# A change to a kernel

A Trainium2 kernel in raw Bass. Each change is traced through the code before it is run; then its result is given, and at the end why.

## The inputs

The reference program's inputs, by name, type and shape:

~~~text
L0_attn_a_x: float32 [16, 256, 128]
L0_attn_a_Wq: float32 [128, 128]
L0_attn_a_bq: float32 [128]
L0_attn_a_Wk: float32 [128, 128]
L0_attn_a_bk: float32 [128]
L0_attn_a_Wv: float32 [128, 128]
L0_attn_a_bv: float32 [128]
L0_attn_b_w_tor: float32 [128, 128]
L0_attn_b_b_tor: float32 [128]
L0_attn_b_in_proj_w: float32 [384, 128]
L0_attn_b_in_proj_b: float32 [384]
L0_attn_b_out_w: float32 [128, 128]
L0_attn_b_out_b: float32 [128]
L0_ffn_Wr: float32 [128, 8]
L0_ffn_Wg: float32 [8, 128, 512]
L0_ffn_Wu: float32 [8, 128, 512]
L0_ffn_Wd: float32 [8, 512, 128]
~~~

## The kernel

This version passes the check below. Parts that the changes do not touch are left out, as marked.

~~~python
from contextlib import ExitStack
import numpy as np
import concourse.bass as bass
from concourse import mybir
F32 = mybir.dt.float32
F32R = mybir.dt.float32r
BF16 = mybir.dt.bfloat16
I32 = mybir.dt.int32
U32 = mybir.dt.uint32
ALU = mybir.AluOpType
ACT = mybir.ActivationFunctionType
X = mybir.AxisListType.X
P = 128
ROWS, POSITIONS, D = 16, 256, 128
TOKENS = ROWS * POSITIONS
TILES = TOKENS // P
HEADS, HD = 16, 8
SCALE = 1.0 / float(np.sqrt(np.float32(HD)))
EPS = 1e-5
BATCH = 4
TB = BATCH * P
QUADS = TILES // BATCH
PAIRS = TILES // 2
# ... lines 24 to 27 left out
STEPS = 72
BEHIND = 3
SPARE = STEPS - TOPK * TOKENS // P
REGION_ROWS = EXPERTS * REGION + SPARE * P
C_IDENT, C_UPPER, C_BIAS, C_EYE, C_EXPERT, C_BASE, C_STEP, C_ROOT, C_TOKEN, C_TAIL, C_HEAD, C_END = (int(x) for x in np.cumsum(
# ... lines 33 to 81 left out
    def sb(name, shape, dt=F32):
        return ctx.enter_context(nc.sbuf_tensor(name, shape, dt))
# ... lines 84 to 93 left out
    k.ident = k.const[:, C_IDENT:C_UPPER]
# ... lines 95 to 111 left out
def setup(k, d):
    nc = k.nc
    weighed, loaded, staged, folded, bias_there, bias_spread, bias_folded, cleared, evened, summed, parted = (
# ... lines 115 to 118 left out
    with ExitStack() as ctx:
        sb = lambda name, shape: ctx.enter_context(nc.sbuf_tensor(f"setup_{name}", shape, F32))
# ... lines 121 to 126 left out
        even = sb("even", [P, P])
# ... lines 128 to 213 left out
def make_table(k, dve, r, ps):
# ... lines 215 to 227 left out
    steps = k.const[:, C_STEP:C_ROOT]
# ... lines 229 to 241 left out
def counted(k, tag, *names):
    return [k.sem(f"{tag}_{x}") for x in names]
def first_layer(k, d):
    nc = k.nc
    tag = "la"
    BLK = 64
# ... lines 248 to 264 stand in the diff
    with ExitStack() as ctx:
        sb = lambda name, shape, dt=F32: ctx.enter_context(nc.sbuf_tensor(f"{tag}_{name}", shape, dt))
        two = lambda name, shape, dt=F32: [sb(f"{name}{u}", shape, dt) for u in range(2)]
        stats, mom, root_in, rstd, nmr = (two(x, s) for x, s in (
# ... lines 269 to 272 left out
        x2T = sb("x2T", [P, TB])
        xT, qT = two("xT", [P, TB]), sb("qT", [P, TB])
        kz = two("kz", [P, 4, TB])
        stand = two("stand", [P, BATCH, 2, 8, 2 * (HD + 1)])
# ... lines 277 to 283 stand in the diff
        top = two("top", [P, BATCH, 8])
        index = sb("index", [P, BATCH, 8], U32)
        hot = two("hot", [P, BATCH, TOPK, EXPERTS])
        both = two("both", [P, BATCH + 1, EXPERTS], BF16)
        spot = sb("spot", [P, BATCH, TOPK, EXPERTS])
        place = sb("place", [P, TILES, TOPK], U32)
        less, rise, total = (two(x, [P, BATCH]) for x in ("less", "rise", "total"))
# ... lines 291 to 297 stand in the diff
        block = ctx.enter_context(nc.Block())
        @block.sync
        def _(sp):
# ... lines 301 to 304 left out
            def keep(c):
                sp.wait_ge(summed, 2 * c + 2)
# ... lines 307 to 327 left out
        def _(pool):
# ... lines 329 to 332 left out
            def root1(c):
# ... lines 334 to 355 left out
            def residual(p):
                pool.wait_ge(divided, p + 1)
                tile = k.stream[:, 2 * p:2 * p + 2, 0:D]
                nc.gpsimd.tensor_tensor(tile, mix[p % 2][:, :, :], tile, ALU.add).then_inc(summed, 1)
# ... lines 360 to 364 left out
            def dispatch(t):
                if t % BATCH == 0:
                    pool.wait_ge(placed, t // BATCH + 1)
# ... lines 368 to 396 stand in the diff
                    pe.wait_ge(flat_copied, 8 * (c - 2) + 7)
                for t in range(BATCH):
                    last = nc.tensor.transpose(psP[0][:, t * P:(t + 1) * P], norm[:, t, :], k.ident)
                last.then_inc(turned, 1)
            def project_k(c):
                pe.wait_ge(copied, c + 1)
                if c >= 1:
                    pe.wait_ge(v_out, c)
                nc.tensor.matmul(psX[:, :], k.wqk[0][:, 1, :], xT[c % 2][:, :], start=True, stop=True).then_inc(k_ready, 1)
            def project_q(c):
                pe.wait_ge(k_out, c + 1)
                nc.tensor.matmul(psX[:, :], k.wqk[0][:, 0, :], xT[c % 2][:, :], start=True, stop=True).then_inc(q_ready, 1)
            def project_v(c):
# ... lines 410 to 414 left out
                for tb in range(2 * BATCH):
                    for cls in range(2):
                        last = nc.tensor.matmul(
                            psX[BLK * cls:BLK * (cls + 1), tb * 64:(tb + 1) * 64], xT[c % 2][:, tb * BLK:(tb + 1) * BLK],
                            k.wv[0][:, cls * 64:(cls + 1) * 64], start=False, stop=tb == 2 * BATCH - 1, tile_position=(0, BLK * cls))
                last.then_inc(v_ready, 1)
# ... lines 421 to 433 stand in the diff
                last.then_inc(logits, 1)
# ... lines 435 to 441 stand in the diff
                nc.tensor.matmul(out, k.ones[:, :], both[u][:, BATCH, :].unsqueeze(1).to_broadcast(wide), start=False, stop=False)
                for t in range(BATCH - 1):
# ... lines 444 to 447 left out
            def score(p, gp):
# ... lines 449 to 451 left out
                if p >= 1:
                    pe.wait_ge(shifted, 2 * (p - 1) + gp + 1)
                for t in range(2):
                    for b in range(2):
                        at = slice((p % 2 * 2 + t) * P + b * BLK, (p % 2 * 2 + t) * P + (b + 1) * BLK)
# ... lines 457 to 462 left out
                last.then_inc(scored, 1)
            def turn(p, gp, w):
                unit = 4 * p + 2 * gp + w
                pe.wait_ge(risen, 2 * p + gp + 1)
                if unit >= 2:
                    pe.wait_ge(flat_copied, unit - 1)
                c = p // 2
                if gp == 0 and w == 0 and p % 2 == 0:
# ... lines 471 to 479 stand in the diff
                last.then_inc(flat, 1)
            def mixing(p):
                c = p // 2
                pe.wait_ge(flat_copied, 4 * p + 4)
                pe.wait_ge(v_out, c + 1)
                if p >= 1:
# ... lines 486 to 543 stand in the diff
                for cls in range(2):
                    last = nc.vector.memset(stand[u][BLK * cls:BLK * (cls + 1), :, :, :, cls * (HD + 1) + HD], 1.0)
            last.then_inc(cleared, 1)
# ... lines 547 to 558 left out
            def measure2(c):
                u = c % 2
                dve.wait_ge(summed, 2 * c + 2)
# ... lines 562 to 570 left out
            def peak(p, gp):
                dve.wait_ge(scored, 2 * p + gp + 1)
                nc.vector.tensor_reduce(most[gp][:, :], psS[gp][:, :].rearrange("p (h k) -> p h k", k=BLK), X, ALU.max)\
                    .then_inc(peaked, 1)
            def shift(p, gp):
                dve.wait_ge(peaked, 2 * p + gp + 1)
                if p >= 2:
                    dve.wait_ge(flat, 4 * (p - 2) + 2 * gp + 2)
                nc.vector.tensor_tensor(prob[p % 2][:, gp, :].rearrange("p (h k) -> p h k", k=BLK),
# ... lines 580 to 587 stand in the diff
                if p >= 2:
                    dve.wait_ge(summed, p - 1)
                nc.vector.tensor_tensor(mix[p % 2][:, :, :].rearrange("p t (i g e) -> p (t i) g e", g=2, e=HD), out[:, :, :, 0:HD],
                                        inverse.unsqueeze(3).to_broadcast([P, 16, 2, HD]), ALU.mult).then_inc(divided, 1)
            def take(c):
                dve.wait_ge(logits, c + 1)
                dve.wait_ge(rooted2, c + 1)
                scale = k.stream[:, c * BATCH:(c + 1) * BATCH, D + 4:D + 5]
                nc.vector.tensor_tensor(logit[:, :, :], psP[1][:, 0:BATCH * EXPERTS].rearrange("p (t e) -> p t e", e=EXPERTS),
                                        scale.to_broadcast([P, BATCH, EXPERTS]), ALU.mult).then_inc(taken, 1)
            def route(c):
# ... lines 599 to 604 left out
                nc.vector.tensor_tensor(less[u][:, :], top[u][:, :, 1], top[u][:, :, 0], ALU.subtract).then_inc(gap, 1)
# ... lines 606 to 625 left out
            def spot_ranks(c):
                u = c % 2
                dve.wait_ge(ranked, c + 1)
                rank = psP[1][:, 0:BATCH * EXPERTS].rearrange("p (t e) -> p t e", e=EXPERTS)
                nc.vector.tensor_tensor(spot[:, :, :, :], hot[u][:, :, :, :],
                                        rank.unsqueeze(2).to_broadcast([P, BATCH, TOPK, EXPERTS]), ALU.mult).then_inc(spotted, 1)
            def find_places(c):
                u = c % 2
                dve.wait_ge(weighed, 3 * c + 3)
                nc.vector.scalar_tensor_tensor(k.stream[:, c * BATCH:(c + 1) * BATCH, D + 3], rise[u][:, :], -1.0,
                                               k.stream[:, c * BATCH:(c + 1) * BATCH, D + 2], ALU.add, ALU.mult)
                dve.wait_ge(spotted, c + 1)
                with nc.allow_low_precision(reason="one term of each sum is not zero, a whole number"):
                    nc.vector.tensor_reduce(place[:, c * BATCH:(c + 1) * BATCH, :], spot[:, :, :, :], X, ALU.add)\
                        .then_inc(placed, 1)
            def weigh(c):
                u = c % 2
                dve.wait_ge(risen2, c + 1)
                nc.vector.tensor_scalar(total[u][:, :], rise[u][:, :], 1.0, None, ALU.add).then_inc(weighed, 1)
                dve.wait_ge(weighed, 3 * c + 1)
                nc.vector.reciprocal(total[u][:, :], total[u][:, :]).then_inc(weighed, 1)
# ... lines 647 to 671 stand in the diff
                    measure1(c + 2)
                if not even and 0 <= c - 1 < QUADS:
# ... lines 674 to 676 left out
        def _(act):
# ... lines 678 to 704 left out
            def out_v(c):
                act.wait_ge(v_ready, c + 1)
                if c >= 2:
                    act.wait_ge(mixed, 2 * (c - 1))
# ... lines 709 to 714 left out
            def out_x2T(c):
                act.wait_ge(turned2, c + 1)
                if c >= 1:
                    act.wait_ge(logits, c)
                nc.scalar.activation(x2T[:, :], psP[1], ACT.Copy).then_inc(copied2, 1)
            def rise_up(p, gp):
                act.wait_ge(shifted, 2 * p + gp + 1)
                nc.scalar.activation(prob[p % 2][:, gp, :], prob[p % 2][:, gp, :], ACT.Exp).then_inc(risen, 1)
            def out_flat(p, gp, w):
                act.wait_ge(flat, 4 * p + 2 * gp + w + 1)
# ... lines 725 to 735 stand in the diff
            def weight_high(s):
# ... lines 737 to 748 stand in the diff
                    normalise1(c + 2)
# ... lines 750 to 759 stand in the diff
                    rise_up(p, 1)
                if even and 0 <= c + 1 < QUADS:
# ... lines 762 to 764 left out
                if here:
                    out_flat(p, 1, 0)
# ... lines 767 to 774 stand in the diff
    BLK = 32
# ... lines 776 to 786 stand in the diff
        "indexed", "hot", "picked", "seen", "ranked", "spotted", "placed", "gap", "risen2", "weighed")
    sent, tails, totals, table_sem = counted(k, tag, "sent", "tails", "totals", "table")
    kept_loaded = counted(k, tag, *(f"kept{c}" for c in range(QUADS)))
    outs_loaded = counted(k, tag, "outs0", "outs1")
    psS = k.wide[0:2]
    psP, psO, psX = k.bank[4:6], k.bank[6], k.bank[7]
    with ExitStack() as ctx:
        sb = lambda name, shape, dt=F32: ctx.enter_context(nc.sbuf_tensor(f"{tag}_{name}", shape, dt))
        two = lambda name, shape, dt=F32: [sb(f"{name}{u}", shape, dt) for u in range(2)]
# ... lines 796 to 804 left out
        kz = two("kz", [P, 4, TB])
        stand = two("stand", [P, BATCH, 4, 4, 4 * (HD + 1)])
        prob = sb("prob", [P, 2, 2 * TB])
# ... lines 808 to 816 stand in the diff
        index = sb("index", [P, BATCH, 8], U32)
        hot = two("hot", [P, BATCH, TOPK, EXPERTS])
        both = two("both", [P, BATCH + 1, EXPERTS], BF16)
        spot = sb("spot", [P, BATCH, TOPK, EXPERTS])
        place = sb("place", [P, TILES, TOPK], U32)
# ... lines 822 to 828 stand in the diff
        block = ctx.enter_context(nc.Block())
        def probT(c, gp, w):
            if w == 0:
                return (probT00, probT10)[gp]
            return probT11 if gp else probT01[c % 2]
        @block.sync
        def _(sp):
            def fetch_outs(c):
                if c >= 2:
                    sp.wait_ge(joined, c - 1)
# ... lines 839 to 850 left out
        def _(pool):
# ... lines 852 to 855 left out
            def root1(c):
# ... lines 857 to 893 left out
                    dispatch((c - 4) * BATCH)
                    dispatch((c - 4) * BATCH + 1)
# ... lines 896 to 902 stand in the diff
                    pe.wait_ge(flat_copied, 4 * (c - 3) + 3)
# ... lines 904 to 908 left out
            def project_k(c):
                pe.wait_ge(copied, c + 1)
                if c >= 6:
                    pe.wait_ge(spotted, c - 5)
                elif c >= 2:
                    pe.wait_ge(v_out, c - 1)
                elif c == 1:
                    pe.wait_ge(q_out, 1)
                nc.tensor.matmul(psX[:, :], k.wqk[1][:, 1, :], xT[c % 2][:, :], start=True, stop=True).then_inc(k_ready, 1)
            def project_q(c):
                pe.wait_ge(k_out, c + 1)
                nc.tensor.matmul(psX[:, :], k.wqk[1][:, 0, :], xT[c % 2][:, :], start=True, stop=True).then_inc(q_ready, 1)
# ... lines 921 to 930 left out
            def turn_x2(c):
                pe.wait_ge(summed, c + 1)
                pe.wait_ge(flat_copied, min(4 * (c + 2) + 4, 4 * QUADS))
                if c >= QUADS - 2:
                    pe.wait_ge(taken, c)
                for t in range(BATCH):
                    last = nc.tensor.transpose(psP[1][:, t * P:(t + 1) * P], k.stream[:, c * BATCH + t, 0:D], k.ident)
                last.then_inc(turned2, 1)
            def route_logits(c):
                pe.wait_ge(copied2, c + 1)
                for t in range(BATCH):
                    last = nc.tensor.matmul(psP[1][:, t * EXPERTS:(t + 1) * EXPERTS], x2T[:, t * P:(t + 1) * P], k.wr[:, :],
                                            start=True, stop=True)
                last.then_inc(logits, 1)
# ... lines 945 to 959 left out
            def score(c, gp):
# ... lines 961 to 970 left out
                for t in range(BATCH):
                    for b in range(4):
                        at = slice(t * P + b * BLK, t * P + (b + 1) * BLK)
# ... lines 974 to 980 left out
            def turn(c, gp, w):
# ... lines 982 to 987 left out
                elif gp == 0:
                    if c >= 3:
                        pe.wait_ge(taken, c - 2)
                    elif c >= 1:
                        pe.wait_ge(flat_copied, 4 * c)
                elif w == 0:
                    if c >= 2:
                        pe.wait_ge(summed, c - 1)
                    else:
                        pe.wait_ge(flat_copied, 4 * c + 1)
                else:
                    pe.wait_ge(flat_copied, 4 * c + 2)
                for i in range(4):
                    at = i // 2 * 512 + (2 * w + i % 2) * P
                    last = nc.tensor.transpose(psP[w][:, i * P:(i + 1) * P], prob[:, gp, at:at + P], k.ident)
                last.then_inc(flat, 1)
            def mixing(c, w):
                o = 2 * c + w
                pe.wait_ge(flat_copied, 4 * c + 4)
                pe.wait_ge(v_out, c + 1)
                if o >= 1:
# ... lines 1009 to 1035 stand in the diff
                nc.tensor.matmul(psP[0].rearrange("p (t c) -> p t c", c=D), k.ones[:, :],
                                 k.offset[1][:, :].unsqueeze(1).to_broadcast([P, BATCH, D]), start=True, stop=False)
                for t in range(BATCH):
                    last = nc.tensor.matmul(psP[0][:, t * P:(t + 1) * P], mixT[:, t * P:(t + 1) * P], k.wout[:, :],
                                            start=False, stop=t == BATCH - 1)
# ... lines 1041 to 1054 stand in the diff
                if 0 <= c + 2 < QUADS:
                    project_k(c + 2)
# ... lines 1057 to 1076 stand in the diff
                    turn_x(c + 3)
                if 0 <= c - 2 < QUADS:
                    turn_x2(c - 2)
            pe.wait_ge(spotted, QUADS)
            pe.wait_ge(seen_there, QUADS)
# ... lines 1082 to 1088 stand in the diff
                for j in range(4):
                    last = nc.vector.memset(stand[u][BLK * j:BLK * (j + 1), :, :, :, j * (HD + 1) + HD], 1.0)
            last.then_inc(cleared, 1)
            number = k.const[:, C_EXPERT:C_BASE]
            def join(c):
# ... lines 1094 to 1096 left out
                nc.vector.tensor_tensor(tile, kept[:, c, :, :], outs[c % 2][:, :, 0:D], ALU.add).then_inc(half_joined, 1)
                dve.wait_ge(half_joined, c + 1)
                nc.vector.tensor_tensor(tile, tile, outs[c % 2][:, :, D:2 * D], ALU.add).then_inc(joined, 1)
            def measure1(c):
                u = c % 2
                dve.wait_ge(joined, c + 1)
# ... lines 1103 to 1123 left out
            def peak(c, gp):
                dve.wait_ge(scored, 2 * c + gp + 1)
                nc.vector.tensor_reduce(most[gp][:, :], psS[gp][:, :].rearrange("p (h k) -> p h k", k=BLK), X, ALU.max)\
                    .then_inc(peaked, 1)
            def shift(c, gp):
                dve.wait_ge(peaked, 2 * c + gp + 1)
                if c >= 1:
                    dve.wait_ge(flat, 4 * (c - 1) + 2 * gp + 2)
                nc.vector.tensor_tensor(prob[:, gp, :].rearrange("p (h k) -> p h k", k=BLK),
                                        psS[gp][:, :].rearrange("p (h k) -> p h k", k=BLK),
                                        most[gp][:, :].unsqueeze(2).to_broadcast([P, 2 * HEADS, BLK]), ALU.subtract)\
# ... lines 1135 to 1148 stand in the diff
                dve.wait_ge(mapped, c + 1)
                tile = k.stream[:, c * BATCH:(c + 1) * BATCH, 0:D]
                nc.vector.tensor_tensor(tile, psP[0].rearrange("p (t c) -> p t c", c=D), tile, ALU.add).then_inc(summed, 1)
            def take(c):
                dve.wait_ge(logits, c + 1)
                dve.wait_ge(rooted2, c + 1)
                scale = k.stream[:, c * BATCH:(c + 1) * BATCH, D + 4:D + 5]
                nc.vector.tensor_tensor(logit[:, :, :], psP[1][:, 0:BATCH * EXPERTS].rearrange("p (t e) -> p t e", e=EXPERTS),
                                        scale.to_broadcast([P, BATCH, EXPERTS]), ALU.mult).then_inc(taken, 1)
            def route(c):
# ... lines 1159 to 1164 left out
                nc.vector.tensor_tensor(less[u][:, :], top[u][:, :, 1], top[u][:, :, 0], ALU.subtract).then_inc(gap, 1)
# ... lines 1166 to 1185 left out
            def spot_ranks(c):
                u = c % 2
                dve.wait_ge(ranked, c + 1)
                rank = psX[:, 0:BATCH * EXPERTS].rearrange("p (t e) -> p t e", e=EXPERTS)
                nc.vector.tensor_tensor(spot[:, :, :, :], hot[u][:, :, :, :],
                                        rank.unsqueeze(2).to_broadcast([P, BATCH, TOPK, EXPERTS]), ALU.mult).then_inc(spotted, 1)
            def find_places(c):
                u = c % 2
                dve.wait_ge(weighed, 3 * c + 3)
                nc.vector.scalar_tensor_tensor(k.stream[:, c * BATCH:(c + 1) * BATCH, D + 3], rise[u][:, :], -1.0,
                                               k.stream[:, c * BATCH:(c + 1) * BATCH, D + 2], ALU.add, ALU.mult)
                dve.wait_ge(spotted, c + 1)
                with nc.allow_low_precision(reason="one term of each sum is not zero, a whole number"):
                    nc.vector.tensor_reduce(place[:, c * BATCH:(c + 1) * BATCH, :], spot[:, :, :, :], X, ALU.add)\
                        .then_inc(placed, 1)
            def weigh(c):
                u = c % 2
                dve.wait_ge(risen2, c + 1)
                nc.vector.tensor_scalar(total[u][:, :], rise[u][:, :], 1.0, None, ALU.add).then_inc(weighed, 1)
                dve.wait_ge(weighed, 3 * c + 1)
                nc.vector.reciprocal(total[u][:, :], total[u][:, :]).then_inc(weighed, 1)
                dve.wait_ge(weighed, 3 * c + 2)
                nc.vector.tensor_scalar(k.stream[:, c * BATCH:(c + 1) * BATCH, D + 2], total[u][:, :], DEPTH_SCALE, None, ALU.mult)\
                    .then_inc(weighed, 1)
            for c in range(-4, QUADS + 5):
                here = 0 <= c < QUADS
                if here:
                    peak(c, 0)
# ... lines 1214 to 1230 stand in the diff
                    route(c - 3)
# ... lines 1232 to 1239 stand in the diff
        @block.scalar
        def _(act):
# ... lines 1242 to 1250 left out
            def out_xT(c):
# ... lines 1252 to 1254 left out
                nc.scalar.activation(xT[c % 2][:, :], psP[0], ACT.Copy).then_inc(copied, 1)
# ... lines 1256 to 1278 left out
            def out_x2T(c):
                act.wait_ge(turned2, c + 1)
                if c >= 1:
                    act.wait_ge(logits, c)
                nc.scalar.activation(x2T[:, :], psP[1], ACT.Copy).then_inc(copied2, 1)
            def out_back(c):
                act.wait_ge(back, c + 1)
                if c >= 1:
                    act.wait_ge(mapped, c)
                nc.scalar.activation(mixT[:, :], psP[0], ACT.Copy).then_inc(back_copied, 1)
            def rise_up(c, gp):
                act.wait_ge(shifted, 2 * c + gp + 1)
                nc.scalar.activation(prob[:, gp, :], prob[:, gp, :], ACT.Exp).then_inc(risen, 1)
            def out_flat(c, gp, w):
                act.wait_ge(flat, 4 * c + 2 * gp + w + 1)
                if c >= 1 and w == 0 and gp == 0:
                    act.wait_ge(mixed, 2 * c - 1)
# ... lines 1296 to 1320 stand in the diff
                    out_k(c + 2)
                if 0 <= c - 2 < QUADS:
# ... lines 1323 to 1335 stand in the diff
                    out_v(c + 1)
                if 0 <= c + 3 < QUADS:
# ... lines 1338 to 1340 left out
def experts(k, d, layer):
# ... lines 1342 to 1347 left out
    placed, weighed, normed = sem("placed"), sem("weighed"), sem("normed")
# ... lines 1349 to 1352 left out
    with ExitStack() as ctx:
        sb = lambda name, shape, dt=F32: ctx.enter_context(nc.sbuf_tensor(f"moe_{tag}_{name}", shape, dt))
# ... lines 1355 to 1468 left out
        def _(dve):
# ... lines 1470 to 1475 left out
            def find_places(n, s):
# ... lines 1477 to 1485 left out
            def weigh(n, s):
                v = s % 4
                placed.wait(dve, n)
                nc.vector.tensor_tensor(weight[v][:, :], other[v][:, :], rows[v][:, D + 2:D + 3], ALU.add).then_inc(weighed.sem, 1)
# ... lines 1490 to 1510 left out
def combine(k, d):
    nc = k.nc
    half_joined, joined = k.sem("join_half"), k.sem("join_joined")
# ... lines 1514 to 1599 left out
~~~

## The check

Each version is built for the chip and then run in the instruction-level simulator with its race detector on. The run must end, and the outputs must be finite and agree with the reference within bounds. A version can fail by a data race, a semaphore race, a deadlock, NaN or inf, wrong values, a read of memory that it has not written, or a refusal by the build. The simulator fills memory that was never written with NaN and refuses most reads of bytes that still belong to an earlier tile.

## Change 1, to the kernel above

~~~diff
--- before.py
+++ after.py
@@ -248,17 +248,16 @@
     (stat, moments, rooted, part_rooted, normed, turned, copied, q_ready, q_out, k_ready, k_out, v_ready, v_out) = counted(
         k, tag, "stat", "moments", "rooted", "part_rooted", "normed", "turned", "copied", "q_ready", "q_out", "k_ready",
         "k_out", "v_ready", "v_out")
-    scored, peaked, shifted, risen, flat, flat_copied, mixed, mixed_copied, flipped, inverted, divided, summed = counted(
-        k, tag, "scored", "peaked", "shifted", "risen", "flat", "flat_copied", "mixed", "mixed_copied", "flipped",
-        "inverted", "divided", "summed")
+    scored, peaked, shifted, risen, flat, flat_copied, mixed, inverted, divided, summed = counted(
+        k, tag, "scored", "peaked", "shifted", "risen", "flat", "flat_copied", "mixed", "inverted", "divided", "summed")
     (stat2, moments2, rooted2, part_rooted2, normed2, turned2, copied2, logits, taken, topped, indexed, hot_there, picked,
      seen_there, ranked, spotted, placed) = counted(
         k, tag, "stat2", "moments2", "rooted2", "part_rooted2", "normed2", "turned2", "copied2", "logits", "taken", "topped",
         "indexed", "hot", "picked", "seen", "ranked", "spotted", "placed")
     (staged0, staged1, staged2, staged3, weights_high, weights_low, wd_loaded, sent, kept, tails, totals, table_sem, gap, risen2, cleared,
-     o_cleared, weighed) = counted(
+     weighed) = counted(
         k, tag, "staged0", "staged1", "staged2", "staged3", "weights_high", "weights_low", "wd_loaded", "sent", "kept", "tails", "totals", "table",
-        "gap", "risen2", "cleared", "o_cleared", "weighed")
+        "gap", "risen2", "cleared", "weighed")
     staged = (staged0, staged1, staged2, staged3)
     psS = k.wide[0:2]
     psP, psO, psX = k.bank[4:6], k.bank[6], k.bank[7]
@@ -277,7 +276,7 @@
         prob = two("prob", [P, 2, 2 * TB])
         probT = [[[sb(f"probT{u}{gp}{w}", [P, TB]) for w in range(2)] for gp in range(2)] for u in range(2)]
         most = two("most", [P, HEADS])
-        side = sb("side", [P, TB])
+        steps = sb("steps", [P, STEPS])
         inv = sb("inv", [P, 2 * HEADS])
         mix = two("mix", [P, 2, D])
         logit = sb("logit", [P, BATCH, EXPERTS])
@@ -291,7 +290,7 @@
         stage = [sb(f"stage{u}", [P, HIDDEN]) for u in range(4)]
         r = Kernel()
         r.totals, r.table_sem = totals, table_sem
-        r.row_f, r.capped = side[:, 0:STEPS], side[0:1, TB // 2:TB // 2 + STEPS + 2 * BEHIND]
+        r.row_f, r.capped = steps[:, 0:STEPS], sb("capped", [1, STEPS + 2 * BEHIND])[:, :]
         r.count_i, r.tiles_i = sb("count_i", [P, EXPERTS], I32), sb("tiles_i", [P, EXPERTS], I32)
         r.tiles_f, r.upto, r.jump = (sb(x, [P, EXPERTS]) for x in ("tiles_f", "upto", "jump"))
         r.past = prob[0][:, 0, 0:STEPS * EXPERTS].rearrange("p (s e) -> p s e", e=EXPERTS)
@@ -368,29 +367,28 @@
                 for j in range(TOPK):
                     pool.indirect_dma_start(d.routed[:, :], bass.IndirectOffsetOnAxis(ap=place[:, t, j:j + 1], axis=0),
                                             k.stream[:, t, :], None).then_inc(sent, 16)
-            for p in range(-4, 2 * QUADS + 6):
+            for p in range(-4, 2 * QUADS + 8):
                 c = p // 2
+                if 0 <= p - 2 < PAIRS:
+                    residual(p - 2)
                 if p % 2 == 0 and 0 <= c - 2 < QUADS:
                     root2(c - 2)
-                if 0 <= p - 2 < PAIRS:
-                    residual(p - 2)
-                if p % 2:
-                    for t in range((c - 2) * BATCH, (c - 2) * BATCH + 2):
+                if p % 2 == 0:
+                    for t in range((c - 3) * BATCH, (c - 3) * BATCH + 2):
                         if 0 <= t < TILES:
                             dispatch(t)
+                    if 0 <= c + 2 < QUADS:
+                        root1(c + 2)
                 else:
                     for t in range((c - 3) * BATCH + 2, (c - 3) * BATCH + 4):
                         if 0 <= t < TILES:
                             dispatch(t)
-                    if 0 <= c + 2 < QUADS:
-                        root1(c + 2)
                 if 0 <= p < EXPERTS:
                     weight_low(2 * p)
                     weight_low(2 * p + 1)
             pool.wait_ge(sent, 16 * TOPK * TILES)
         @block.tensor
         def _(pe):
-            pe.wait_ge(o_cleared, 1)
             def turn_x(c):
                 pe.wait_ge(normed, c + 1)
                 if c >= 2:
@@ -421,13 +419,14 @@
             def turn_x2(c):
                 pe.wait_ge(summed, 2 * c + 2)
                 pe.wait_ge(flat_copied, min(8 * (c + 2), 4 * PAIRS))
-                if c == QUADS - 1:
+                if c >= 1:
                     pe.wait_ge(spotted, c)
                 for t in range(BATCH):
                     last = nc.tensor.transpose(psP[1][:, t * P:(t + 1) * P], k.stream[:, c * BATCH + t, 0:D], k.ident)
                 last.then_inc(turned2, 1)
             def route_logits(c):
                 pe.wait_ge(copied2, c + 1)
+                pe.wait_ge(flat_copied, min(8 * (c + 2) + 4, 4 * PAIRS))
                 for t in range(BATCH):
                     last = nc.tensor.matmul(psP[1][:, t * EXPERTS:(t + 1) * EXPERTS], x2T[:, t * P:(t + 1) * P], k.wr[:, :],
                                             start=True, stop=True)
@@ -435,7 +434,7 @@
             def route_ranks(c):
                 u = c % 2
                 pe.wait_ge(picked, c + 1)
-                pe.wait_ge(flat_copied, min(8 * (c + 2) + 4, 4 * PAIRS))
+                pe.wait_ge(flat_copied, min(8 * (c + 3), 4 * PAIRS))
                 out = psP[1][:, 0:BATCH * EXPERTS].rearrange("p (t e) -> p t e", e=EXPERTS)
                 wide = [P, BATCH, EXPERTS]
                 nc.tensor.matmul(out, k.ones[:, :], k.region[:, :].unsqueeze(1).to_broadcast(wide), start=True, stop=False)
@@ -471,9 +470,9 @@
                     pe.wait_ge(copied, min(c + 2, QUADS))
                 if gp == 0 and w == 1 and c >= 2:
                     if p % 2 == 0:
+                        pe.wait_ge(copied2, c - 1)
+                    else:
                         pe.wait_ge(taken, c - 1)
-                    else:
-                        pe.wait_ge(spotted, c - 1)
                 for i in range(4):
                     at = ((i // 2 * 2 + w) * 4 + i % 2 * 2) * BLK
                     last = nc.tensor.transpose(psP[w][:, i * P:(i + 1) * P], prob[p % 2][:, gp, at:at + P], k.ident)
@@ -486,58 +485,50 @@
                     pe.wait_ge(divided, p)
                 for t in range(2):
                     for gp in range(2):
-                        for b in range(2):
-                            for i in range(4):
-                                col = t * 256 + gp * P + b * BLK
+                        for i in range(4):
+                            for b in range(2):
+                                col = ((2 * t + gp) * 4 + i) * 2 * (HD + 1)
                                 last = nc.tensor.matmul(
-                                    psO[32 * i:32 * i + 2 * (HD + 1), col:col + BLK],
-                                    stand[c % 2][:, p % 2 * 2 + t, b, 4 * gp + i, :],
-                                    probT[p % 2][gp][t][:, i * P + b * BLK:i * P + (b + 1) * BLK], start=True, stop=True,
-                                    tile_position=(0, 32 * i))
+                                    psO[BLK * b:BLK * (b + 1), col:col + 2 * (HD + 1)],
+                                    probT[p % 2][gp][t][:, i * P + b * BLK:i * P + (b + 1) * BLK],
+                                    stand[c % 2][:, p % 2 * 2 + t, b, 4 * gp + i, :], start=True, stop=True,
+                                    tile_position=(0, BLK * b))
                 last.then_inc(mixed, 1)
-            def flip(p):
-                pe.wait_ge(mixed_copied, p + 1)
-                for x in range(4):
-                    last = nc.tensor.transpose(psO[:, x * P:(x + 1) * P], side[:, x * P:(x + 1) * P], k.ident)
-                last.then_inc(flipped, 1)
             for p in range(-3, 2 * QUADS + 6):
                 c = p // 2
                 even = p % 2 == 0
                 here, ahead, behind = 0 <= p < PAIRS, 0 <= p + 1 < PAIRS, 0 <= p - 1 < PAIRS
+                if behind:
+                    mixing(p - 1)
+                if even and 0 <= c + 1 < QUADS:
+                    project_k(c + 1)
                 if ahead:
                     score(p + 1, 0)
-                if behind:
-                    mixing(p - 1)
                 if even and 0 <= c - 2 < QUADS:
-                    route_logits(c - 2)
-                if even and 0 <= c + 1 < QUADS:
-                    project_k(c + 1)
+                    turn_x2(c - 2)
                 if here:
                     turn(p, 0, 0)
                     turn(p, 0, 1)
-                if ahead:
-                    score(p + 1, 1)
-                if behind:
-                    flip(p - 1)
                 if even and 0 <= c + 1 < QUADS:
                     project_q(c + 1)
                 if not even and 0 <= c + 1 < QUADS:
                     project_v(c + 1)
+                if ahead:
+                    score(p + 1, 1)
                 if here:
                     turn(p, 1, 0)
                     turn(p, 1, 1)
                 if even and 0 <= c - 2 < QUADS:
+                    route_logits(c - 2)
+                if not even and 0 <= c - 2 < QUADS:
                     route_ranks(c - 2)
                 if not even and 0 <= c + 2 < QUADS:
                     turn_x(c + 2)
-                if not even and 0 <= c - 1 < QUADS:
-                    turn_x2(c - 1)
             pe.wait_ge(spotted, QUADS)
             pe.wait_ge(seen_there, QUADS)
             nc.tensor.matmul(psX[:, 0:EXPERTS], k.ones[:, :], both[QUADS % 2][:, BATCH, :], start=True, stop=True).then_inc(totals, 1)
         @block.vector
         def _(dve):
-            nc.vector.memset(psO, 0.0).then_inc(o_cleared, 1)
             nc.vector.memset(both[0][:, BATCH, :], 0.0)
             dve.wait_ge(cleared, 1)
             for u in range(2):
@@ -580,8 +571,8 @@
                                         psS[gp][:, :].rearrange("p (h k) -> p h k", k=BLK),
                                         most[gp][:, :].unsqueeze(2).to_broadcast([P, HEADS, BLK]), ALU.subtract).then_inc(shifted, 1)
             def divide(p):
-                dve.wait_ge(flipped, p + 1)
-                out = psO.rearrange("p (i w) -> p i w", w=32)[:, :, 0:2 * (HD + 1)].rearrange("p i (g e) -> p i g e", e=HD + 1)
+                dve.wait_ge(mixed, p + 1)
+                out = psO[:, 0:16 * 2 * (HD + 1)].rearrange("p (i g e) -> p i g e", g=2, e=HD + 1)
                 inverse = inv[:, :].rearrange("p (i g) -> p i g", g=2)
                 nc.vector.reciprocal(inverse, out[:, :, :, HD]).then_inc(inverted, 1)
                 dve.wait_ge(inverted, p + 1)
@@ -647,25 +638,26 @@
                 dve.wait_ge(weighed, 3 * c + 2)
                 nc.vector.tensor_scalar(k.stream[:, c * BATCH:(c + 1) * BATCH, D + 2], total[u][:, :], DEPTH_SCALE, None, ALU.mult)\
                     .then_inc(weighed, 1)
-            for p in range(-4, 2 * QUADS + 6):
+            for p in range(-4, 2 * QUADS + 7):
                 c = p // 2
                 even = p % 2 == 0
                 here = 0 <= p < PAIRS
                 if here:
                     peak(p, 0)
                     shift(p, 0)
-                if even and 0 <= c - 2 < QUADS:
+                if even and 0 <= c - 3 < QUADS:
+                    spot_ranks(c - 3)
+                if not even and 0 <= c - 2 < QUADS:
                     take(c - 2)
-                if not even and 0 <= c - 2 < QUADS:
-                    spot_ranks(c - 2)
-                    weigh(c - 2)
-                    find_places(c - 2)
                 if here:
                     peak(p, 1)
                     shift(p, 1)
                 if 0 <= p - 1 < PAIRS:
                     divide(p - 1)
-                if even and 0 <= c - 2 < QUADS:
+                if even and 0 <= c - 3 < QUADS:
+                    weigh(c - 3)
+                    find_places(c - 3)
+                if not even and 0 <= c - 2 < QUADS:
                     route(c - 2)
                     count(c - 2)
                 if even and 0 <= c + 2 < QUADS:
@@ -725,11 +717,6 @@
                 if p >= 2 and gp == 0 and w == 0:
                     act.wait_ge(mixed, p - 1)
                 nc.scalar.activation(probT[p % 2][gp][w][:, :], psP[w], ACT.Copy).then_inc(flat_copied, 1)
-            def out_side(p):
-                act.wait_ge(mixed, p + 1)
-                if p >= 1:
-                    act.wait_ge(flipped, p)
-                nc.scalar.activation(side[:, :], psO, ACT.Copy).then_inc(mixed_copied, 1)
             def rise_gap(c):
                 act.wait_ge(gap, c + 1)
                 nc.scalar.activation(rise[c % 2][:, :], less[c % 2][:, :], ACT.Exp).then_inc(risen2, 1)
@@ -737,12 +724,12 @@
                 act.wait_ge(staged[s % 4], 16 * (s // 4 + 1))
                 nc.scalar.activation(k.wgu[:, s // 2, s % 2, 0, :], stage[s % 4][:, :], ACT.Copy).then_inc(weights_high, 1)
             act.wait_ge(cleared, 2)
-            for p in range(-4, 2 * QUADS + 6):
+            for p in range(-4, 2 * QUADS + 7):
                 c = p // 2
                 even = p % 2 == 0
-                here, behind = 0 <= p < PAIRS, 0 <= p - 1 < PAIRS
-                if not even and 0 <= c - 2 < QUADS:
-                    rise_gap(c - 2)
+                here = 0 <= p < PAIRS
+                if even and 0 <= c - 3 < QUADS:
+                    rise_gap(c - 3)
                 if here:
                     rise_up(p, 0)
                 if not even and 0 <= c + 2 < QUADS:
@@ -750,10 +737,10 @@
                 if 0 <= p < EXPERTS:
                     weight_high(2 * p)
                     weight_high(2 * p + 1)
-                if behind:
-                    out_side(p - 1)
                 if even and 0 <= c + 1 < QUADS:
                     out_k(c + 1)
+                if even and 0 <= c - 2 < QUADS:
+                    out_x2T(c - 2)
                 if here:
                     out_flat(p, 0, 0)
                     out_flat(p, 0, 1)
@@ -767,8 +754,6 @@
                     out_flat(p, 1, 1)
                 if not even and 0 <= c + 2 < QUADS:
                     out_xT(c + 2)
-                if not even and 0 <= c - 1 < QUADS:
-                    out_x2T(c - 1)
 def second_layer(k, d):
     nc = k.nc
     tag = "lb"
@@ -776,11 +761,10 @@
     (stat, moments, rooted, part_rooted, normed, turned, copied, q_ready, q_out, k_ready, k_out, v_ready, v_out) = counted(
         k, tag, "stat", "moments", "rooted", "part_rooted", "normed", "turned", "copied", "q_ready", "q_out", "k_ready",
         "k_out", "v_ready", "v_out")
-    scored, peaked, shifted, risen, flat, flat_copied, mixed, mixed_copied, flipped, inverted, divided = counted(
-        k, tag, "scored", "peaked", "shifted", "risen", "flat", "flat_copied", "mixed", "mixed_copied", "flipped",
-        "inverted", "divided")
-    back, back_copied, mapped, summed, half_joined, joined, cleared, o_cleared = counted(
-        k, tag, "back", "back_copied", "mapped", "summed", "half_joined", "joined", "cleared", "o_cleared")
+    scored, peaked, shifted, risen, flat, flat_copied, mixed, inverted, divided = counted(
+        k, tag, "scored", "peaked", "shifted", "risen", "flat", "flat_copied", "mixed", "inverted", "divided")
+    back, back_copied, mapped, summed, half_joined, joined, cleared = counted(
+        k, tag, "back", "back_copied", "mapped", "summed", "half_joined", "joined", "cleared")
     (stat2, moments2, rooted2, part_rooted2, normed2, turned2, copied2, logits, taken, topped, indexed, hot_there, picked,
      seen_there, ranked, spotted, placed, gap, risen2, weighed) = counted(
         k, tag, "stat2", "moments2", "rooted2", "part_rooted2", "normed2", "turned2", "copied2", "logits", "taken", "topped",
@@ -808,9 +792,9 @@
         probT00, probT10, probT11 = (sb(f"probT{x}", [P, TB]) for x in ("00", "10", "11"))
         probT01 = two("probT01", [P, TB])
         most = two("most", [P, 2 * HEADS])
-        side = sb("side", [P, TB])
+        steps = sb("steps", [P, STEPS])
         inv = sb("inv", [P, 2 * HEADS])
-        mix = sb("mix", [P, BATCH, D])
+        mix = two("mix", [P, BATCH, D])
         mixT = sb("mixT", [P, TB])
         logit = sb("logit", [P, BATCH, EXPERTS])
         top = two("top", [P, BATCH, 8])
@@ -822,7 +806,7 @@
         less, rise, total = (two(x, [P, BATCH]) for x in ("less", "rise", "total"))
         r = Kernel()
         r.totals, r.table_sem = totals, table_sem
-        r.row_f, r.capped = side[:, 0:STEPS], side[0:1, TB // 2:TB // 2 + STEPS + 2 * BEHIND]
+        r.row_f, r.capped = steps[:, 0:STEPS], sb("capped", [1, STEPS + 2 * BEHIND])[:, :]
         r.count_i, r.tiles_i = sb("count_i", [P, EXPERTS], I32), sb("tiles_i", [P, EXPERTS], I32)
         r.tiles_f, r.upto, r.jump = (sb(x, [P, EXPERTS]) for x in ("tiles_f", "upto", "jump"))
         r.past = prob[:, 0, 0:STEPS * EXPERTS].rearrange("p (s e) -> p s e", e=EXPERTS)
@@ -896,7 +880,6 @@
             pool.wait_ge(sent, 16 * TOPK * TILES)
         @block.tensor
         def _(pe):
-            pe.wait_ge(o_cleared, 1)
             def turn_x(c):
                 pe.wait_ge(normed, c + 1)
                 if c >= 3:
@@ -1009,27 +992,22 @@
                     pe.wait_ge(divided, o)
                 for t2 in range(2):
                     for gp in range(2):
-                        for b in range(4):
-                            for g2 in range(2):
-                                col = t2 * 256 + gp * P + b * BLK
+                        for g2 in range(2):
+                            for b in range(4):
+                                col = ((2 * t2 + gp) * 2 + g2) * 4 * (HD + 1)
                                 at = (g2 * 2 + t2) * P + b * BLK
                                 last = nc.tensor.matmul(
-                                    psO[64 * g2:64 * g2 + 4 * (HD + 1), col:col + BLK],
-                                    stand[c % 2][:, 2 * w + t2, b, 2 * gp + g2, :], probT(c, gp, w)[:, at:at + BLK],
-                                    start=True, stop=True, tile_position=(0, 64 * g2))
+                                    psO[BLK * b:BLK * (b + 1), col:col + 4 * (HD + 1)], probT(c, gp, w)[:, at:at + BLK],
+                                    stand[c % 2][:, 2 * w + t2, b, 2 * gp + g2, :], start=True, stop=True,
+                                    tile_position=(0, BLK * b))
                 last.then_inc(mixed, 1)
-            def flip(c, w):
-                pe.wait_ge(mixed_copied, 2 * c + w + 1)
-                for x in range(4):
-                    last = nc.tensor.transpose(psO[:, x * P:(x + 1) * P], side[:, x * P:(x + 1) * P], k.ident)
-                last.then_inc(flipped, 1)
             def turn_back(c):
                 pe.wait_ge(divided, 2 * c + 2)
                 pe.wait_ge(flat_copied, min(4 * (c + 2) + 1, 4 * QUADS))
                 if c == QUADS - 1:
                     pe.wait_ge(summed, c)
                 for t in range(BATCH):
-                    last = nc.tensor.transpose(psP[0][:, t * P:(t + 1) * P], mix[:, t, :], k.ident)
+                    last = nc.tensor.transpose(psP[0][:, t * P:(t + 1) * P], mix[c % 2][:, t, :], k.ident)
                 last.then_inc(back, 1)
             def map_out(c):
                 pe.wait_ge(back_copied, c + 1)
@@ -1041,14 +1019,14 @@
                 last.then_inc(mapped, 1)
             for c in range(-3, QUADS + 5):
                 here, ahead, behind = 0 <= c < QUADS, 0 <= c + 1 < QUADS, 0 <= c - 1 < QUADS
-                if ahead:
-                    score(c + 1, 0)
                 if 0 <= c - 4 < QUADS:
                     route_ranks(c - 4)
                 if 0 <= c - 3 < QUADS:
                     route_logits(c - 3)
                 if behind:
                     mixing(c - 1, 0)
+                if ahead:
+                    score(c + 1, 0)
                 if here:
                     turn(c, 0, 0)
                     turn(c, 0, 1)
@@ -1057,20 +1035,16 @@
                 if 0 <= c - 2 < QUADS:
                     turn_back(c - 2)
                 if behind:
-                    flip(c - 1, 0)
+                    mixing(c - 1, 1)
                 if ahead:
                     score(c + 1, 1)
-                if behind:
-                    mixing(c - 1, 1)
                 if 0 <= c - 2 < QUADS:
                     map_out(c - 2)
-                if 0 <= c + 2 < QUADS:
-                    project_q(c + 2)
                 if here:
                     turn(c, 1, 0)
                     turn(c, 1, 1)
-                if behind:
-                    flip(c - 1, 1)
+                if 0 <= c + 2 < QUADS:
+                    project_q(c + 2)
                 if ahead:
                     project_v(c + 1)
                 if 0 <= c + 3 < QUADS:
@@ -1082,7 +1056,6 @@
             nc.tensor.matmul(psX[:, 0:EXPERTS], k.ones[:, :], both[QUADS % 2][:, BATCH, :], start=True, stop=True).then_inc(totals, 1)
         @block.vector
         def _(dve):
-            nc.vector.memset(psO, 0.0).then_inc(o_cleared, 1)
             nc.vector.memset(both[0][:, BATCH, :], 0.0)
             dve.wait_ge(cleared, 1)
             for u in range(2):
@@ -1135,14 +1108,14 @@
                     .then_inc(shifted, 1)
             def divide(c, w):
                 o = 2 * c + w
-                dve.wait_ge(flipped, o + 1)
-                out = psO.rearrange("p (i w) -> p i w", w=64)[:, :, 0:4 * (HD + 1)].rearrange("p i (g e) -> p i g e", e=HD + 1)
+                dve.wait_ge(mixed, o + 1)
+                out = psO[:, 0:8 * 4 * (HD + 1)].rearrange("p (i g e) -> p i g e", g=4, e=HD + 1)
                 inverse = inv[:, :].rearrange("p (i g) -> p i g", g=4)
                 nc.vector.reciprocal(inverse, out[:, :, :, HD]).then_inc(inverted, 1)
                 dve.wait_ge(inverted, o + 1)
-                if c >= 1:
-                    dve.wait_ge(back, c)
-                nc.vector.tensor_tensor(mix[:, 2 * w:2 * w + 2, :].rearrange("p t (i g e) -> p (t i) g e", g=4, e=HD),
+                if c >= 2:
+                    dve.wait_ge(back, c - 1)
+                nc.vector.tensor_tensor(mix[c % 2][:, 2 * w:2 * w + 2, :].rearrange("p t (i g e) -> p (t i) g e", g=4, e=HD),
                                         out[:, :, :, 0:HD], inverse.unsqueeze(3).to_broadcast([P, 8, 4, HD]), ALU.mult)\
                     .then_inc(divided, 1)
             def add_map(c):
@@ -1214,17 +1187,20 @@
                     shift(c, 0)
                 if 0 <= c - 4 < QUADS:
                     spot_ranks(c - 4)
+                if 0 <= c - 3 < QUADS:
+                    take(c - 3)
+                if 0 <= c - 1 < QUADS:
+                    divide(c - 1, 0)
+                if 0 <= c - 4 < QUADS:
                     weigh(c - 4)
                     find_places(c - 4)
-                if 0 <= c - 3 < QUADS:
-                    take(c - 3)
                 if 0 <= c + 3 < QUADS:
                     measure1(c + 3)
-                if 0 <= c - 1 < QUADS:
-                    divide(c - 1, 0)
                 if here:
                     peak(c, 1)
                     shift(c, 1)
+                if 0 <= c - 1 < QUADS:
+                    divide(c - 1, 1)
                 if 0 <= c - 2 < QUADS:
                     add_map(c - 2)
                 if 0 <= c - 3 < QUADS:
@@ -1232,8 +1208,6 @@
                     count(c - 3)
                 if 0 <= c - 2 < QUADS:
                     measure2(c - 2)
-                if 0 <= c - 1 < QUADS:
-                    divide(c - 1, 1)
                 if 0 <= c + 4 < QUADS:
                     join(c + 4)
             make_table(k, dve, r, psX)
@@ -1296,25 +1270,16 @@
                 if c >= 1 and w == 1 and gp == 1:
                     act.wait_ge(mixed, 2 * c)
                 nc.scalar.activation(probT(c, gp, w)[:, :], psP[w], ACT.Copy).then_inc(flat_copied, 1)
-            def out_side(c, w):
-                o = 2 * c + w
-                act.wait_ge(mixed, o + 1)
-                if o >= 1:
-                    act.wait_ge(flipped, o)
-                nc.scalar.activation(side[:, :], psO, ACT.Copy).then_inc(mixed_copied, 1)
             def rise_gap(c):
                 act.wait_ge(gap, c + 1)
                 nc.scalar.activation(rise[c % 2][:, :], less[c % 2][:, :], ACT.Exp).then_inc(risen2, 1)
             act.wait_ge(cleared, 2)
             for c in range(-3, QUADS + 5):
-                here, behind = 0 <= c < QUADS, 0 <= c - 1 < QUADS
+                here = 0 <= c < QUADS
                 if 0 <= c - 4 < QUADS:
                     rise_gap(c - 4)
                 if here:
                     rise_up(c, 0)
-                if behind:
-                    out_side(c - 1, 0)
-                if here:
                     out_flat(c, 0, 0)
                     out_flat(c, 0, 1)
                 if 0 <= c + 2 < QUADS:
@@ -1323,13 +1288,10 @@
                     out_back(c - 2)
                 if here:
                     rise_up(c, 1)
-                if behind:
-                    out_side(c - 1, 1)
+                    out_flat(c, 1, 0)
+                    out_flat(c, 1, 1)
                 if 0 <= c + 2 < QUADS:
                     out_q(c + 2)
-                if here:
-                    out_flat(c, 1, 0)
-                    out_flat(c, 1, 1)
                 if 0 <= c + 3 < QUADS:
                     normalise1(c + 3)
                 if 0 <= c + 1 < QUADS:
~~~

### Trace

1. Hunks in order.
 - First-layer names: `mixed_copied`, `flipped` and `o_cleared` go.
 - `side` [P,512] goes. `steps` [P,72] and `capped` [1,78] take over `r.row_f` and `r.capped`.
 - Pool loop: `residual` precedes `root2`, the first-half dispatches move to `c-3`, and `root1` stays at even p.
 - The tensor engine's `o_cleared` wait goes.
 - Waits change in `turn_x2`, `route_logits`, `route_ranks` and `turn`.
 - `mixing` swaps its operands and writes psO packed; `flip` goes.
 - The tensor, vector and scalar loops are reordered, and the psO memset and `out_side` go.
 - `divide` reads psO[:, 0:288] after `mixed`.
 - Second layer: the same, with `mix` doubled, `back` waited one quad later, and loops reordered.

2. Shapes of the new first-layer `mixing`. Stationary is `probT[...][:, i*P+b*BLK : ...]` [128,64]; moving is `stand[...]` [128,18]; the output is 64 partitions by 18 columns at tile (0,64b). This is lhsT.T @ rhs, queries on partitions. The largest column start is ((2+1)*4+3)*18 = 270, ending at 288, inside the 512 words of bank 6. The output start partition, 0 or 64, matches the tile position. The operands are legal.

3. Does the layout match the reader? The old route put (t,gp,i) at 32*((2t+gp)*4+i) after the transposes; the new one puts it at 18 times the same index. `divide` views 16 groups of g=2, e=9 and reads sums at e=8. `inv` has 16*2 = 32 columns, and mix's `(t i)` index is t*8+gp*4+i. The same order results.

4. Is psO wholly written without the memset? i, gp, t and b cover columns 0..287 on partitions 0..127, and `divide` reads only those. Each matmul has `start=True`. The Trainium skill's PSUM page says first_mm clears bits and not data, so earlier column groups keep their numbers, and nothing later accumulates on them. No NaN enters here.

5. psO ordering. `mixing(p)` waits `divided >= p`, so `divide(p-1)` has read the bank. `divide(p)` waits `mixed >= p+1`. With scalar's `out_side` gone, the pair closes both ways. Mixing's two b tiles are column tiles in different quadrants, which may share a bank.

6. psP[1], first layer, middle trip c=5 (p=10, 11).
 - p=10: `turn_x2(3)` waits `flat_copied >= 40`, all copies through pair 9, and `spotted >= 3`, so ranks of quad 2 are read.
 - `turn(10,0,1)` waits `copied2 >= 4`: `out_x2T(3)` has finished reading.
 - `route_logits(3)` waits `flat_copied >= 44`, through unit (10,1,1).
 - p=11: `turn(11,0,1)` waits `taken >= 4`, i.e. `take(3)`.
 - `route_ranks(3)` waits `picked >= 4` and `flat_copied >= 48`, through pair 11.
 - p=12: `turn_x2(4)` waits `spotted >= 4`.
 Each writer waits for the last reader. At c=2 the turn waits are `copied2 >= 1` and `taken >= 1`, both for quad 0. At the tail the `min(..., 4*PAIRS)` caps apply and no turns remain.

7. psP[0], same trip: `turn_x(7)` at p=11 waits `flat_copied >= 8*5+7 = 47`, unit (11,1,0). `turn(12,0,0)` waits `copied >= 8`. That fits.

8. Can the first-layer loops lock? Take p=10. Tensor: `mixing(9)` needs `divided >= 9`, from vector iteration 9. `score(11,0)` needs `shift(10,0)`, whose scores came at iteration 9. `turn_x2(3)` needs `spot_ranks(2)`, directly after `shift(10,0)`, on ranks issued at tensor iteration 9; it also needs `summed >= 8`, i.e. `residual(7)` at pool iteration 9. Scalar: `out_k(6)` then `out_x2T(3)`, the order in which tensor issues `project_k(6)` and `turn_x2(3)`, before `out_flat(10,0,0)`. Vector p=11: `take(3)` needs logits from tensor 10 and `root2(3)` from pool 10. `count(3)` follows `divide(10)`, fed by `mixing(10)` at the top of tensor 11, and `route_ranks(3)` is at its end. No backward dependency appears.

9. Pool: at p=12, `dispatch(12)` waits `placed >= 4`, from `find_places(3)` in vector iteration 12. That needs `rise_gap(3)` at the head of scalar iteration 12 and `ranked >= 4` from tensor 11. Then `root1(8)` serves `normalise1(8)` at scalar 13; `measure1(8)` runs in vector 12. At p=13 `dispatch(14)` and `dispatch(15)` need no new wait because `placed` is already 4. The last dispatches are at p=2*QUADS+5, below the range end.

10. One reorder moves `project_q(c+1)` ahead of `score(p+1,1)`, while `qT` is one buffer. At p=10 `out_q(6)` would write qT while `score(11,1)` still reads quad 5. Formerly tensor order put q_ready after that score. Whether `out_q` waits on `scored` is in left-out lines. The printed siblings state such waits even where order implied them (`act.wait_ge(logits, c)` in `out_x2T`, `mapped` in `out_back`). If it does wait, no cycle follows: `score(11,1)` needs only `shift(10,1)`, and `out_q` follows `rise_up(10,1)`. This remains open as a possible race.

11. Router buffers. `spot_ranks(c-3)` at even p precedes `count(c-2)` at odd p, so vector has seen `ranked` for quad c-3 before overwriting the running-total row. `weigh(c-3)` precedes `route(c-2)`. `logit` is written by `take(c-2)` and read by `route(c-2)` in one trip.

12. Second-layer `mixing`: probT slice [128,32], stand slice [128,36], output psO[32b:32b+32] at tile (0,32b). The last column is 7*36+36 = 288. Group index (2*t2+gp)*2+g2 is what `divide` reads with i=8, g=4; per tile it is 2*gp+g2, matching `stand`'s index. Correct.

13. `mix` is now double. At c=5, `divide(4,·)` waits `back >= 3`, so `turn_back(2)` has read mix[0]; `turn_back(3)` reads mix[1]. `turn_back` waits `divided >= 2c+2`. No overlap.

14. Second-layer order at c=5. Tensor: `mixing(4,0)` (mixed 9), `turn(5,0,·)`, `project_k(7)` (spotted 2), `turn_back(3)`, `mixing(4,1)` needing `divided >= 9`. Vector gives this at `divide(4,0)`, after `take(2)`, whose logits tensor issued at the trip's head. `score(6,1)` needs `shift(5,1)`, ahead of `divide(4,1)`. `map_out(3)` needs `out_back(3)`, ahead of `rise_up(5,1)` on scalar. `turn(5,1,0)` needs `summed >= 4`, from `add_map(3)` after `divide(4,1)`, whose mixing is already issued. `project_q(7)` follows both turns, matching `out_flat(5,1,·)` before `out_q(7)`. No cycle.

15. probT there: `out_flat(5,0,0)` waits `mixed >= 9`, covering probT00 and probT10; `out_flat(5,1,1)` waits `mixed >= 10`. probT01 alternates. psP[0]: `turn_back(3)` waits `flat_copied >= 21`, unit (5,0,0).

16. Space and table. The first layer shrinks by 2048-288-312 bytes per partition; the second grows by 600. The total cannot be formed. `steps` and `capped` have first writes in `make_table`, whose lines are left out; the old bytes held attention leftovers there, unusable as table input.

17. Weighing. The printed waits cover each changed bank and buffer, and the packed layout agrees in both layers. The riskiest new access is `turn_x2` writing psP[1] a trip later than before; `pe.wait_ge(spotted, c)` closes it. The residual doubts are `out_q` against `score(p+1,1)` and 600 bytes of space. The forecast is a pass.

Verdict before the run: it passes the check (chance of passing: 82 in 100).

### Result

The version passed the check. It also gave the right result on a Trainium2 chip.

## Why change 1 passed

A near version deadlocked:

~~~text
DeadlockException: Deadlock detected!
simulate(): machine quiescent with 17 timeline(s) still parked — deadlock:
  Core 0: DVE waits for PE, PE waits for DVE.
  The program has branches, so an instruction said to be still to come may never run.
  Core 0: DVE is stuck at I-8340 (TensorTensor, kernel.py:1118): lb_back (Sem123) is 1 and must be >= 2. PE I-6861 (Matmult, kernel.py:1010) would add 1, but comes 10 instructions after I-6849, where PE is stuck; 6 more instructions would add to it.
  Core 0: PE is stuck at I-6849 (Matmult, kernel.py:985): lb_taken (Sem138) is 0 and 
~~~

From that version to this one:

~~~diff
--- before.py
+++ after.py
@@ -795,5 +795,5 @@
         steps = sb("steps", [P, STEPS])
         inv = sb("inv", [P, 2 * HEADS])
-        mix = sb("mix", [P, BATCH, D])
+        mix = two("mix", [P, BATCH, D])
         mixT = sb("mixT", [P, TB])
         logit = sb("logit", [P, BATCH, EXPERTS])
@@ -1008,5 +1008,5 @@
                     pe.wait_ge(summed, c)
                 for t in range(BATCH):
-                    last = nc.tensor.transpose(psP[0][:, t * P:(t + 1) * P], mix[:, t, :], k.ident)
+                    last = nc.tensor.transpose(psP[0][:, t * P:(t + 1) * P], mix[c % 2][:, t, :], k.ident)
                 last.then_inc(back, 1)
             def map_out(c):
@@ -1114,7 +1114,7 @@
                 nc.vector.reciprocal(inverse, out[:, :, :, HD]).then_inc(inverted, 1)
                 dve.wait_ge(inverted, o + 1)
-                if c >= 1:
-                    dve.wait_ge(back, c)
-                nc.vector.tensor_tensor(mix[:, 2 * w:2 * w + 2, :].rearrange("p t (i g e) -> p (t i) g e", g=4, e=HD),
+                if c >= 2:
+                    dve.wait_ge(back, c - 1)
+                nc.vector.tensor_tensor(mix[c % 2][:, 2 * w:2 * w + 2, :].rearrange("p t (i g e) -> p (t i) g e", g=4, e=HD),
                                         out[:, :, :, 0:HD], inverse.unsqueeze(3).to_broadcast([P, 8, 4, HD]), ALU.mult)\
                     .then_inc(divided, 1)
@@ -1186,10 +1186,10 @@
                     peak(c, 0)
                     shift(c, 0)
-                if 0 <= c - 1 < QUADS:
-                    divide(c - 1, 0)
                 if 0 <= c - 4 < QUADS:
                     spot_ranks(c - 4)
                 if 0 <= c - 3 < QUADS:
                     take(c - 3)
+                if 0 <= c - 1 < QUADS:
+                    divide(c - 1, 0)
                 if 0 <= c - 4 < QUADS:
                     weigh(c - 4)
~~~

The easiest break is in the second layer, between `divide` and `take` on the vector queue. At c=3 the tensor queue reaches `turn(3,0,1)`, where `pe.wait_ge(taken, c - 2)` needs taken 1 from `take(0)`. `turn_back(1)`, which would raise back to 2, comes later on that queue.

The near version issued `divide(2,0)` ahead of `take(0)`, with one `mix` and `dve.wait_ge(back, c)`, so back had to be 2. The message matches: DVE stuck with lb_back 1, needing 2, and PE stuck with lb_taken 0, ten instructions before I-6861. Each queue's blocked head hides the increment that the other needs.

Two things open the cycle here. `take(c - 3)` now stands before `divide(c - 1, 0)`, so taken reaches 1 once the logits from the head of the tensor trip arrive. And `dve.wait_ge(back, c - 1)` asks only for back 1, already given by `turn_back(0)` a trip earlier; `mix[c % 2]` makes that weaker wait safe. By the code either alone opens this cycle (not run). The kernel before the change had one `mix` and the stricter wait, and was protected by `take` standing before `divide`. The rule, in-order queues with blocking waits, comes from code and message.

The trace in hindsight. The forecast was right. Steps 13 and 14 decided it. Step 13 closes reuse of `mix`. Step 14 puts `divide(4,0)` "after take(2)" but never names the wait of `turn(5,0,1)` for taken 3, so it only partly reaches the near fault.
Step 9 is false: "Then root1(8) serves normalise1(8) at scalar 13; measure1(8) runs in vector 12". TILES is 32 and QUADS is 8, so `0 <= c + 2 < QUADS` fails at c=6 and none of the three is called; the last is quad 7, at c=5.
Step 10 rested on left-out lines of `out_q` and guessed from siblings. The run shows no race on `qT`; the chip run gave the right result. Step 16's doubts, room for 600 bytes and first writes by `make_table`, are settled for this build and run.

To carry over. When a change reorders calls on one in-order queue, list each wait at a call's head and check that the other queue can issue its increment without anything that now stands behind that call, starting from the first trip where both waits are active.
